# A change to a kernel

A Trainium2 kernel in raw Bass. Each change is traced through the code before it is run; then its result is given, and at the end why.

## The inputs

From the reference program:

~~~python
kernel_name = 'mk_xattn_ffn_d1_seqx_r4_78af33'
~~~

The reference program's inputs, by name, type and shape:

~~~text
x: float32 [4, 512, 512]
ctx_512: float32 [4, 512, 128]
L0_xattn_Wq: float32 [128, 128]
L0_xattn_Wk: float32 [128, 128]
L0_xattn_gamma_raw: float32 []
L0_ffn_input_ids: int32 [4, 256]
L0_ffn_gate_w: float32 [16, 512]
L0_ffn_gate_b: float32 [16]
L0_ffn_W1: float32 [16, 352, 512]
L0_ffn_W3: float32 [16, 352, 512]
L0_ffn_W2: float32 [16, 512, 352]
L0_ffn_Ws1: float32 [352, 512]
L0_ffn_Ws3: float32 [352, 512]
L0_ffn_Ws2: float32 [512, 352]
~~~

## The kernel

This version passes the check below. Parts that the changes do not touch are left out, as marked.

~~~python
from contextlib import ExitStack
import numpy as np
import concourse.bass as bass
from concourse import mybir
ALU = mybir.AluOpType
ACT = mybir.ActivationFunctionType
AX_X = mybir.AxisListType.X
F32 = mybir.dt.float32
BF16 = mybir.dt.bfloat16
I32 = mybir.dt.int32
U32 = mybir.dt.uint32
P = 128
EPS = 1e-5
HEADS = 4
TOP_K_RATIO = 0.3
CAP = 256
SEARCH_STEPS = 5
BIG = 1e30
class Count:
    def __init__(self):
        self.value = 0
    def up(self, n=1):
        self.value += n
        return self.value
# ... lines 25 to 41 left out
def build(nc, x, ctxT, WqT, WkT, gamma_raw, gateT, gate_b, W1T, W3T, W2T, Ws1T, Ws3T, Ws2T, out):
    B, N, D = x.shape
    DC = ctxT.shape[1]
    E, _, DK, I = W1T.shape
    T = B * N
    NT = N // P
    TILES = T // P
    MI = -(-I // P)
    LAST = I - (MI - 1) * P
    IP = MI * P
    HALVES = CAP // P
    COLS = E * HALVES
    KTH = max(1, int(N * TOP_K_RATIO))
    SHARED = T // CAP
# ... lines 56 to 61 stand in the diff
    out_rows = out.rearrange("b n d -> (b n) d")
    xn_rows = nc.dram_tensor("xn_rows", [T, D], F32).ap()
    turns, fills = bank_turns(B)
    with ExitStack() as ctx:
        def sb(name, shape, dt=F32):
            return ctx.enter_context(nc.sbuf_tensor(name, shape, dt))
        def sem(name):
            return ctx.enter_context(nc.semaphore(name))
        bank = {n: ctx.enter_context(nc.psum_tensor(f"bank_{n}", [P, 512], F32)) for n in ("t0", "t1", "s")}
        gu_bank = [ctx.enter_context(nc.psum_tensor(f"gu_bank{m}", [P, 512], F32)) for m in range(MI)]
        y_bank = [ctx.enter_context(nc.psum_tensor(f"y_bank{a}", [P, D], F32)) for a in range(HALVES)]
        ident = sb("ident", [P, P])
        upper = sb("upper", [P, P])
        ones = sb("ones", [P, P])
        iota_row = sb("iota_row", [P, P])
# ... lines 77 to 83 stand in the diff
        x_all = sb("x_all", [P, TILES, D])
        ctx_sb = sb("ctx_sb", [P, B, N])
        wq_sb = sb("wq_sb", [P, DC])
        wk_sb = sb("wk_sb", [P, DC])
        gate_sb = sb("gate_sb", [P, DK, E])
        w1_sb = [sb(f"w1_sb{r}", [P, DK, IP]) for r in range(3)]
        w3_sb = [sb(f"w3_sb{r}", [P, DK, IP]) for r in range(3)]
        w2_sb = [sb(f"w2_sb{r}", [P, MI, D]) for r in range(3)]
        q_sb = sb("q_sb", [P, N])
# ... lines 93 to 106 stand in the diff
        thr = sb("thr", [P, NT])
        open_rows = sb("open_rows", [P, NT])
        open_q = sb("open_q", [32, 32])
# ... lines 110 to 116 stand in the diff
        ln_a = sb("ln_a", [P, NT])
        ln_mul = sb("ln_mul", [P, NT])
        ln_add = sb("ln_add", [P, NT])
        xn = sb("xn", [P, NT, D])
# ... lines 121 to 126 stand in the diff
        best_i = sb("best_i", [P, NT, 8], U32)
        choice = sb("choice", [P, 2, NT])
        onehot = sb("onehot", [P, 2, NT, E])
        picked = sb("picked", [P, 2, NT, E])
        weight = sb("weight", [P, 2, NT])
        total = sb("total", [P, NT])
        mask = sb("mask", [P, NT, E])
        before = sb("before", [P, NT + 1, E])
        place = sb("place", [P, NT, E])
# ... lines 136 to 145 stand in the diff
        x_slots = [sb(f"x_slots{r}", [P, HALVES, D]) for r in range(2)]
        silu_g = sb("silu_g", [P, MI, CAP])
        up_u = sb("up_u", [P, MI, CAP])
        hidden = sb("hidden", [P, MI, CAP])
        y_sb = [sb(f"y_sb{r}", [P, HALVES, D]) for r in range(2)]
        wq_loaded, wk_loaded, small_loaded = sem("wq_loaded"), sem("wk_loaded"), sem("small_loaded")
        ctx_loaded = [sem(f"ctx_loaded{b}") for b in range(B)]
        x_loaded = [sem(f"x_loaded{b}") for b in range(B)]
        w13_loaded = [sem(f"w13_loaded{r}") for r in range(3)]
        w2_loaded = [sem(f"w2_loaded{r}") for r in range(3)]
        consts_ready = sem("consts_ready")
        pads_ready = sem("pads_ready")
        gamma_ready = sem("gamma_ready")
        filled = {n: sem(f"filled_{n}") for n in bank}
        drained = {n: sem(f"drained_{n}") for n in bank}
        qk_ready = sem("qk_ready")
# ... lines 162 to 170 stand in the diff
        h_ready, y_ready, y_copied, y_added = sem("h_ready"), sem("y_ready"), sem("y_copied"), sem("y_added")
        stored = [sem(f"stored{r}") for r in range(2)]
        gathered = [[sem(f"gathered{r}{a}") for a in range(HALVES)] for r in range(2)]
        scattered = sem("scattered")
        act_step, dve_step, pool_step = sem("act_step"), sem("dve_step"), sem("pool_step")
        block = ctx.enter_context(nc.Block())
        def load_expert(sp, w1, w3, w2, r):
            sp.dma_start(w1_sb[r][:, :, 0:I], w1).then_inc(w13_loaded[r], 16)
            sp.dma_start(w3_sb[r][:, :, 0:I], w3).then_inc(w13_loaded[r], 16)
            sp.dma_start(w2_sb[r][:, 0:MI - 1, :],
                         w2[0:(MI - 1) * P, :].rearrange("(c p) d -> p c d", p=P)).then_inc(w2_loaded[r], 16)
            sp.dma_start(w2_sb[r][0:LAST, MI - 1, :], w2[(MI - 1) * P:I, :]).then_inc(w2_loaded[r], 16)
        @block.sync
        def _(sp):
# ... lines 185 to 188 left out
            sp.dma_start(bias_b[:, :], gate_b.partition_broadcast(P)).then_inc(small_loaded, 16)
            sp.dma_start(gate_sb[:, :, :], gateT.rearrange("(c p) e -> p c e", p=P)).then_inc(small_loaded, 16)
            for b in range(B):
                if b:
                    sp.dma_start(ctx_sb[:, b, :], ctxT[b]).then_inc(ctx_loaded[b], 16)
                sp.dma_start(x_all[:, NT * b:NT * b + NT, :],
                             x[b].rearrange("(j p) d -> p j d", p=P)).then_inc(x_loaded[b], 16)
# ... lines 196 to 223 left out
        def _(pe):
# ... lines 225 to 244 left out
            def turn_adjacency(b):
                pe.wait_ge(adj_ready, NT * (b + 1))
                for i in range(NT):
                    dst, done = take(("adjT", b, i))
                    for j in range(NT):
                        last = nc.tensor.transpose(dst[:, j * P:(j + 1) * P], adj[:, j, i * P:(i + 1) * P], ident[:, :])
                    last.then_inc(done, 1)
            def turn_rows(dst, src):
                for c in range(DK):
                    last = nc.tensor.transpose(dst[:, c * P:(c + 1) * P], src[:, c * P:(c + 1) * P], ident[:, :])
                return last
            def batch_rows(b):
                for j in range(NT):
                    pe.wait_ge(xn_ready, NT * b + j + 1)
                    dst, done = take(("xT", b, j))
                    turn_rows(dst, xn[:, j, :]).then_inc(done, 1)
            def gate(b):
                if b == 0:
                    pe.wait_ge(small_loaded, 48)
                dst, done = take(("gate", b))
                for j in range(NT):
                    pe.wait_ge(xT_ready, NT * b + j + 1)
                    for c in range(DK):
                        last = nc.tensor.matmul(dst[:, j * E:(j + 1) * E],
                                                xT[j // 2][:, c, (j % 2) * P:(j % 2 + 1) * P], gate_sb[:, c, :],
                                                start=(c == 0), stop=(c == DK - 1))
                last.then_inc(done, 1)
            def places(b):
                pe.wait_ge(mask_ready, b + 1)
                dst, done = take(("place", b))
                nc.tensor.matmul(dst[:, 0:NT * E], upper[:, :], mask[:, :, :], start=True, stop=False)
                nc.tensor.matmul(dst[:, 0:NT * E], ones[:, :], before[:, 0:NT, :],
                                 start=False, stop=True).then_inc(done, 1)
            def slot_table(b):
                pe.wait_ge(hot_ready, b + 1)
                dst, done = take(("table", b))
                if b == 0:
                    for a in range(HALVES):
                        for e in range(E):
                            for h in range(HALVES):
# ... lines 285 to 293 stand in the diff
                for m in range(MI):
                    for w, at in ((w1_sb[s], 0), (w3_sb[s], CAP)):
                        for c in range(DK):
                            last = nc.tensor.matmul(gu_bank[m][:, at:at + CAP], w[:, c, m * P:(m + 1) * P],
                                                    xT[r][:, c, :], start=(c == 0), stop=(c == DK - 1))
                    last.then_inc(gu_ready, 1)
            def down(n, s):
                for m in range(MI):
                    pe.wait_ge(h_ready, MI * n + m + 1)
                    rows = P if m < MI - 1 else LAST
                    for a in range(HALVES):
                        if m == 0:
                            if not isinstance(n, int) or n > 0:
                                pe.wait_ge(y_copied, HALVES * n - HALVES + a + 1)
                        last = nc.tensor.matmul(y_bank[a][:, :], hidden[0:rows, m, a * P:(a + 1) * P],
                                                w2_sb[s][0:rows, m, :], start=(m == 0), stop=(m == MI - 1))
                        if m == MI - 1:
                            last.then_inc(y_ready, 1)
            def expert_rows(n, r, count):
                for a in range(HALVES):
                    pe.wait_ge(gathered[r][a], 16 * count)
# ... lines 315 to 357 left out
        def _(act):
            steps = Count()
            def chained(ins):
                ins.then_inc(act_step, 1)
                act.wait_ge(act_step, steps.up())
# ... lines 363 to 366 left out
            def attention(b):
                for name, dst, scale in (("q", q_sb, SIM_SCALE), ("k", k_sb, 1.0)):
                    src, free = given((name, b))
                    nc.scalar.activation(dst[:, :], src[:, :], ACT.Copy, scale=scale).then_inc(qk_ready, 1)
                    free_after(free)
                if b:
                    act.wait_ge(adj_added, NT * b)
                for j in range(NT):
                    src, free = given(("sim", b, j))
                    nc.scalar.activation(sim[:, j, :], src[:, :], ACT.Copy).then_inc(sim_ready, 1)
                    nc.scalar.activation(adj[:, j, :], src[:, :], ACT.Tanh, scale=0.5).then_inc(tanh_ready, 1)
# ... lines 378 to 404 stand in the diff
                    dst = xT[j // 2][:, :, (j % 2) * P:(j % 2 + 1) * P]
                    if b:
                        act.wait_ge(gu_ready, MI * (2 * b - 2 + j // 2) + MI)
                    chained(nc.scalar.activation(dst, src[:, :].rearrange("p (c t) -> p c t", c=DK), ACT.Copy))
                    act.sem_inc(xT_ready, 1)
                    act.sem_inc(free, 1)
                src, free = given(("gate", b))
                if b:
                    act.wait_ge(mask_ready, b)
                chained(nc.scalar.activation(logit[:, :, :], src[:, 0:NT * E].rearrange("p (j e) -> p j e", j=NT),
# ... lines 415 to 426 stand in the diff
                n = SHARED + 2 * i + r
                for m in range(MI):
                    act.wait_ge(gu_ready, MI * n + m + 1)
                    nc.scalar.activation(silu_g[:, m, :], gu_bank[m][:, 0:CAP], ACT.Silu).then_inc(silu_ready, 1)
                if isinstance(i, int) and i == 0:
                    act.wait_ge(stored[r], 16 * (SHARED // 2))
                else:
                    act.wait_ge(scattered, 16 * HALVES * (2 * i + r - 1))
                for a in range(HALVES):
                    act.wait_ge(y_ready, HALVES * n + a + 1)
                    nc.scalar.activation(y_sb[r][:, a, :], y_bank[a][:, :], ACT.Copy,
                                         scale=table[:, 1, bass.ds(HALVES * (2 * i + r) + a, 1)]).then_inc(y_copied, 1)
            expert(0, 0)
            expert(0, 1)
            with act.Fori(1, E // 2) as i:
                expert(i, 0)
                expert(i, 1)
# ... lines 444 to 452 stand in the diff
                return bank[which], drained[which]
            def stats(rows, mv, done):
                for j in range(NT):
                    last = nc.vector.bn_stats(bn[:, j, :], rows(j))
                chained(last)
                for j in range(NT):
                    last = nc.vector.bn_aggr(mv[:, j, :], bn[:, j, :])
                chained(last)
                dve.sem_inc(done, 1)
# ... lines 462 to 469 stand in the diff
                    nc.vector.scalar_tensor_tensor(out=dst, in0=std_s[:, :], scalar=z, in1=mv_s[:, :, 0],
# ... lines 471 to 481 stand in the diff
                        last = nc.vector.copy_predicated(bracket[:, side, :, :],
                                                         m[:, :].unsqueeze(1).to_broadcast([P, 2, NT]), probe[:, :, :])
                    chained(last)
# ... lines 485 to 533 stand in the diff
            def adjacency(b):
                dve.wait_ge(sig_ready, b + 1)
# ... lines 536 to 559 stand in the diff
                for j in range(NT):
                    last = nc.vector.max_index(best_i[:, j, :], best[:, j, :], biased[:, j, :])
                chained(last)
                chained(nc.vector.tensor_copy(choice[:, :, :], best_i[:, :, 0:2].rearrange("p j k -> p k j")))
                for k in range(2):
                    last = nc.vector.tensor_tensor(onehot[:, k, :, :],
                                                   iota_row[:, 0:E].unsqueeze(1).to_broadcast([P, NT, E]),
                                                   choice[:, k, :].unsqueeze(2).to_broadcast([P, NT, E]), ALU.is_equal)
                chained(last)
# ... lines 569 to 575 left out
                dve.sem_inc(mask_ready, 1)
# ... lines 577 to 579 left out
                for k in range(2):
                    last = nc.vector.tensor_tensor(weight[:, k, :], weight[:, k, :], total[:, :], ALU.mult)
                chained(last)
            def place_tokens(b):
                src, free = given(("place", b))
                chained(nc.vector.tensor_copy(place[:, :, :], src[:, 0:NT * E].rearrange("p (j e) -> p j e", j=NT)))
                dve.sem_inc(free, 1)
                for k in range(2):
                    last = nc.vector.tensor_tensor(picked[:, k, :, :], onehot[:, k, :, :], place[:, :, :], ALU.mult)
                chained(last)
                chained(nc.vector.tensor_reduce(slot[:, :, :], picked[:, :, :, :], AX_X, ALU.add))
                chained(nc.vector.tensor_scalar(upper_half[:, :, :], slot[:, :, :], float(P), None, ALU.is_ge))
                chained(nc.vector.scalar_tensor_tensor(out=slot[:, :, :], in0=upper_half[:, :, :], scalar=-float(P),
# ... lines 593 to 610 stand in the diff
                                                        float(CAP - 1), ALU.subtract, ALU.add))
# ... lines 612 to 621 stand in the diff
                src, free = given(("table", b))
                got = src[:, 0:3 * COLS].rearrange("p (v c) -> p v c", v=3)
                if b == 0:
                    nc.vector.tensor_copy(table[:, :, :], got)
                    chained(nc.vector.tensor_copy(spare_tab[:, :], src[:, 3 * COLS:4 * COLS]))
                    chained(nc.vector.tensor_tensor(spare_tab[:, :], spare_tab[:, :], src[:, 4 * COLS:5 * COLS], ALU.add))
                else:
                    chained(nc.vector.tensor_tensor(table[:, :, :], table[:, :, :], got, ALU.add))
                dve.sem_inc(free, 1)
            nc.vector.memset(before[:, 0, :], 0.0)
            prepare(0)
            for b in range(B):
                search(b)
                if b:
                    choose(b - 1)
                threshold(b)
                if b:
                    place_tokens(b - 1)
# ... lines 640 to 650 left out
            nc.vector.tensor_tensor(slot_token[:, :], spare_tab[:, :], table[:, 0, :], ALU.add).then_inc(table_ready, 1)
# ... lines 652 to 657 left out
            def expert(i, r, more):
                n = SHARED + 2 * i + r
                for m in range(MI):
                    dve.wait_ge(silu_ready, MI * n + m + 1)
# ... lines 662 to 672 left out
        def _(pool):
            steps = Count()
            def chained(ins):
                ins.then_inc(pool_step, 1)
                pool.wait_ge(pool_step, steps.up())
# ... lines 678 to 692 left out
            pool.sem_inc(consts_ready, 1)
            for r in range(3):
                for w in (w1_sb[r], w3_sb[r]):
                    last = nc.gpsimd.memset(w[:, :, I:IP], 0.0)
            last.then_inc(pads_ready, 1)
            def spread(b):
                pool.wait_ge(sim_stats, b + 1)
                nc.gpsimd.tensor_tensor(std_s[:, :], mv_s[:, :, 1], half_power[:, 0:NT], ALU.pow).then_inc(std_ready, 1)
            def sigmoids(b):
                if b == 0:
                    pool.wait_ge(gamma_ready, 1)
# ... lines 704 to 729 stand in the diff
                    nc.gpsimd.tensor_scalar(xn[:, j, :], x_all[:, NT * b + j, :], ln_a[:, j:j + 1],
                                            ln_add[:, j:j + 1], ALU.mult, ALU.add).then_inc(xn_ready, 1)
                pool.wait_ge(xn_ready, NT * (b + 1))
            def scores(b):
# ... lines 734 to 743 stand in the diff
                    pool.wait_ge(u_ready, MI * n + m + 1)
                    pool.wait_ge(silu_ready, MI * n + m + 1)
                    nc.gpsimd.tensor_tensor(hidden[:, m, :], silu_g[:, m, :], up_u[:, m, :],
                                            ALU.mult).then_inc(h_ready, 1)
            def add_residual(n):
                for a in range(HALVES):
                    pool.wait_ge(y_copied, HALVES * n + a + 1)
                    nc.gpsimd.tensor_tensor(y_sb[n % 2][:, a, :], y_sb[n % 2][:, a, :], x_all[:, HALVES * n + a, :],
                                            ALU.add).then_inc(y_added, 1)
            def gather(e):
                r = e % 2
                for a in range(HALVES):
                    if e >= 2:
                        pool.wait_ge(filled[f"t{a}"], fills[f"t{a}"] + e - 1)
                    at = HALVES * e + a
# ... lines 759 to 762 left out
            def scatter(e):
                for a in range(HALVES):
                    at = HALVES * e + a
                    pool.wait_ge(y_copied, HALVES * (SHARED + e) + a + 1)
                    if at:
                        pool.wait_ge(scattered, 16 * at)
                    nc.gpsimd.indirect_dma_start(
                        out=out_rows[:, :], out_offset=bass.IndirectOffsetOnAxis(ap=slot_token[:, at:at + 1], axis=0),
                        in_=y_sb[e % 2][:, a, :], in_offset=None, compute_op=ALU.add,
                    ).then_inc(scattered, 16)
# ... lines 773 to 786 stand in the diff
                    base(b + 1)
                hidden_values(2 * b + 1)
                if not more:
                    pool.wait_ge(table_ready, 1)
                    pool.wait_ge(xn_stored, 16 * B)
# ... lines 792 to 797 stand in the diff
                if e + 2 < E:
                    gather(e + 2)
                scatter(e)
_OUT = (4, 512, 512)
def kernel(x, ctx_512, L0_xattn_Wq, L0_xattn_Wk, L0_xattn_gamma_raw, L0_ffn_input_ids, L0_ffn_gate_w, L0_ffn_gate_b,
# ... lines 803 to 826 left out
    for name, a in laid.items():
        a = np.ascontiguousarray(a)
        arrays[f"in_{name}"] = a
        args.append(nc.dram_tensor(f"in_{name}", a.shape, mybir.dt.from_np(a.dtype), kind="ExternalInput").ap())
    args.append(nc.dram_tensor("out_0", _OUT, F32, kind="ExternalOutput").ap())
# ... lines 832 to 834 left out
~~~

## The check

Each version is built for the chip and then run in the instruction-level simulator with its race detector on. The run must end, and the outputs must be finite and agree with the reference within bounds. A version can fail by a data race, a semaphore race, a deadlock, NaN or inf, wrong values, a read of memory that it has not written, or a refusal by the build. The simulator fills memory that was never written with NaN and refuses most reads of bytes that still belong to an earlier tile.

## Change 1, to the kernel above

~~~diff
--- before.py
+++ after.py
@@ -56,6 +56,7 @@
     SIM_SCALE = 1.0 / (float(np.sqrt(np.float32(DC // HEADS))) * HEADS)
     Z_START, Z_LOW, Z_HIGH = 0.52, -0.3, 1.3
     COUNT_LOW, COUNT_HIGH, COUNT_AIM = 0.618 * N, 0.097 * N, KTH - 4.0
+    BY_DVE = NT // 2
     SAMPLE = N // 2
     assert DC == P and DK == D // P and T % CAP == 0 and HALVES == 2 and NT == 4 and D == N == 512
     x_rows = x.rearrange("b n d -> (b n) d")
@@ -77,7 +78,7 @@
         iota_slot = sb("iota_slot", [P, CAP], BF16)
         token_id = sb("token_id", [P, TILES])
         token_id16 = sb("token_id16", [P, HALVES], BF16)
-        half_power = sb("half_power", [P, NT * E])
+        half_power = sb("half_power", [P, NT])
         neg_half_power = sb("neg_half_power", [P, NT])
         gamma_c = sb("gamma_c", [P, 4])
         bias_b = sb("bias_b", [P, E])
@@ -93,14 +94,17 @@
         k_sb = sb("k_sb", [P, N])
         sim = sb("sim", [P, NT, N])
         adj = sb("adj", [P, NT, N])
-        junk = sb("junk", [P, NT, N], BF16)
-        below = sb("below", [P, N])
+        above = sb("above", [P, NT, N], BF16)
+        signs = sb("signs", [P, N], BF16)
+        below = [sb(f"below{r}", [P, N]) for r in range(2)]
         probe = sb("probe", [P, 2, NT])
         bracket = sb("bracket", [P, 2, 2, NT])
         is_low = sb("is_low", [P, NT], I32)
         is_high = sb("is_high", [P, NT], I32)
         step_a = sb("step_a", [P, NT])
         step_b = sb("step_b", [P, NT])
+        step_c = sb("step_c", [P, NT])
+        exact = sb("exact", [P, NT])
         need = sb("need", [P, NT])
         top8 = sb("top8", [P, NT, 8])
         pick8 = sb("pick8", [P, NT, 8])
@@ -110,7 +114,9 @@
         open_t = sb("open_t", [32, 32])
         open_i = sb("open_i", [1, 1], I32)
         bn = sb("bn", [P, NT, 6])
-        mv_x = sb("mv_x", [P, NT, 2])
+        x_sum = sb("x_sum", [P, 2, TILES])
+        x_mean = sb("x_mean", [P, NT])
+        x_var = sb("x_var", [P, NT])
         mv_s = sb("mv_s", [P, NT, 2])
         mv_y = sb("mv_y", [P, NT, 2])
         std_s = sb("std_s", [P, NT])
@@ -121,6 +127,7 @@
         xT = [sb(f"xT{r}", [P, DK, CAP]) for r in range(2)]
         logit = sb("logit", [P, NT, E])
         soft = sb("soft", [P, NT, E])
+        rough = sb("rough", [P, NT, E])
         score = sb("score", [P, NT, E])
         biased = sb("biased", [P, NT, E])
         best = sb("best", [P, NT, 8])
@@ -136,10 +143,10 @@
         slot = sb("slot", [P, 2, NT])
         upper_half = sb("upper_half", [P, 2, NT])
         column = sb("column", [P, 2, NT])
-        spare = sb("spare", [P, HALVES, E], BF16)
+        spare = sb("spare", [P, HALVES, E])
         spare_hot = sb("spare_hot", [P, HALVES, E, CAP], BF16)
-        row_hot = sb("row_hot", [P, 2 * NT, P])
-        col_hot = sb("col_hot", [P, 2 * NT, 3, COLS])
+        row_hot = sb("row_hot", [P, 2, NT, P])
+        col_hot = sb("col_hot", [P, 3, 2, NT, COLS])
         table = sb("table", [P, 3, COLS])
         spare_tab = sb("spare_tab", [P, COLS])
         slot_token = sb("slot_token", [P, COLS], I32)
@@ -162,9 +169,10 @@
         sim_ready, tanh_ready = sem("sim_ready"), sem("tanh_ready")
         sim_stats, std_ready = sem("sim_stats"), sem("std_ready")
         sig_ready, adj_ready, adj_added = sem("sig_ready"), sem("adj_ready"), sem("adj_added")
-        x_stats, base_ready = sem("x_stats"), sem("base_ready")
+        probe_ready, signs_ready = sem("probe_ready"), sem("signs_ready")
+        x_stats = sem("x_stats")
         x1_stats, xn_ready, xn_stored = sem("x1_stats"), sem("xn_ready"), sem("xn_stored")
-        soft_ready, score_ready = sem("soft_ready"), sem("score_ready")
+        soft_ready, score_ready, rough_ready = sem("soft_ready"), sem("score_ready"), sem("rough_ready")
         mask_ready, hot_ready, table_ready = sem("mask_ready"), sem("hot_ready"), sem("table_ready")
         logit_ready = sem("logit_ready")
         xT_ready, gu_ready, silu_ready, u_ready = sem("xT_ready"), sem("gu_ready"), sem("silu_ready"), sem("u_ready")
@@ -285,9 +293,10 @@
                                 at = (3 + a) * COLS + HALVES * e + h
                                 nc.tensor.matmul(dst[:, at:at + 1], spare_hot[:, a, e, h * P:(h + 1) * P],
                                                  token_id16[:, a:a + 1], start=True, stop=True)
-                for k in range(2 * NT):
-                    last = nc.tensor.matmul(dst[:, 0:3 * COLS], row_hot[:, k, :], col_hot[:, k, :, :],
-                                            start=(k == 0), stop=(k == 2 * NT - 1))
+                for k in range(2):
+                    for j in range(NT):
+                        last = nc.tensor.matmul(dst[:, 0:3 * COLS], row_hot[:, k, j, :], col_hot[:, :, k, j, :],
+                                                start=(k == j == 0), stop=(k == 1 and j == NT - 1))
                 last.then_inc(done, 1)
             def gate_up(n, r, s):
                 pe.wait_ge(xT_ready, HALVES * n + HALVES)
@@ -378,27 +387,43 @@
                     free_after(free)
             def free_after(free):
                 act.drain().then_inc(free, 1)
-            def hidden_values(n):
-                for m in range(MI):
-                    act.wait_ge(gu_ready, MI * n + m + 1)
-                    if n:
-                        act.wait_ge(h_ready, MI * (n - 1) + m + 1)
-                    nc.scalar.activation(silu_g[:, m, :], gu_bank[m][:, 0:CAP], ACT.Silu).then_inc(silu_ready, 1)
-                    nc.scalar.activation(up_u[:, m, :], gu_bank[m][:, CAP:2 * CAP], ACT.Copy).then_inc(u_ready, 1)
+            def hidden_values(n, m):
+                act.wait_ge(gu_ready, MI * n + m + 1)
+                if n:
+                    act.wait_ge(h_ready, MI * (n - 1) + m + 1)
+                nc.scalar.activation(silu_g[:, m, :], gu_bank[m][:, 0:CAP], ACT.Silu).then_inc(silu_ready, 1)
+                nc.scalar.activation(up_u[:, m, :], gu_bank[m][:, CAP:2 * CAP], ACT.Copy).then_inc(u_ready, 1)
             def result(n):
                 for a in range(HALVES):
                     act.wait_ge(y_ready, HALVES * n + a + 1)
                     if n >= 2:
                         act.wait_ge(stored[n % 2], 16 * (n // 2))
                     nc.scalar.activation(y_sb[n % 2][:, a, :], y_bank[a][:, :], ACT.Copy).then_inc(y_copied, 1)
+            def row_sums(b):
+                act.wait_ge(x_loaded[b], 16)
+                for j in range(NT):
+                    t = NT * b + j
+                    for k, f in ((0, ACT.Copy), (1, ACT.Square)):
+                        chained(nc.scalar.activation(signs[:, :], x_all[:, t, :], f, accum_out=x_sum[:, k, t:t + 1]))
+                act.sem_inc(x_stats, 1)
+            def count(b, k):
+                act.wait_ge(probe_ready, SEARCH_STEPS * b + k + 1)
+                for j in range(BY_DVE, NT):
+                    chained(nc.scalar.activation(signs[:, :], sim[:, j, :], ACT.Sign, scale=-1.0,
+                                                 bias=probe[:, 0, j:j + 1], accum_out=probe[:, 1, j:j + 1]))
+                act.sem_inc(signs_ready, 1)
             act.wait_ge(small_loaded, 48)
             chained(nc.scalar.activation(gamma_c[:, 1:2], gamma_c[:, 0:1], ACT.Tanh, scale=0.5))
             nc.scalar.activation(gamma_c[:, 2:3], gamma_c[:, 1:2], ACT.Copy, scale=-0.5, bias=0.5)
             nc.scalar.activation(gamma_c[:, 3:4], gamma_c[:, 1:2], ACT.Copy, scale=0.125,
                                  bias=0.125).then_inc(gamma_ready, 1)
             attention(0)
+            row_sums(0)
+            for k in range(SEARCH_STEPS):
+                count(0, k)
             for b in range(B):
-                if b + 1 < B:
+                more = b + 1 < B
+                if more:
                     attention(b + 1)
                 for j in range(NT):
                     src, free = given(("xT", b, j))
@@ -415,12 +440,30 @@
                                              ACT.Copy))
                 act.sem_inc(free, 1)
                 act.sem_inc(logit_ready, 1)
-                hidden_values(2 * b)
+                if more:
+                    count(b + 1, 0)
+                hidden_values(2 * b, 0)
+                if more:
+                    count(b + 1, 1)
+                hidden_values(2 * b, 1)
+                if more:
+                    count(b + 1, 2)
+                hidden_values(2 * b, 2)
                 chained(nc.scalar.activation(soft[:, :, :], logit[:, :, :], ACT.Abs))
                 chained(nc.scalar.activation(soft[:, :, :], soft[:, :, :], ACT.Exp, scale=-1.0))
                 nc.scalar.activation(soft[:, :, :], soft[:, :, :], ACT.Ln, bias=1.0).then_inc(soft_ready, 1)
+                if more:
+                    count(b + 1, 3)
+                act.wait_ge(score_ready, b + 1)
+                chained(nc.scalar.activation(rough[:, :, :], score[:, :, :], ACT.Ln))
+                nc.scalar.activation(rough[:, :, :], rough[:, :, :], ACT.Exp, scale=0.5).then_inc(rough_ready, 1)
+                if more:
+                    count(b + 1, 4)
                 result(2 * b)
-                hidden_values(2 * b + 1)
+                if more:
+                    row_sums(b + 1)
+                for m in range(MI):
+                    hidden_values(2 * b + 1, m)
                 result(2 * b + 1)
             act.wait_ge(table_ready, 1)
             def expert(i, r):
@@ -444,9 +487,13 @@
         @block.vector
         def _(dve):
             steps = Count()
+            def mark(ins):
+                ins.then_inc(dve_step, 1)
+                return steps.up()
+            def after(n):
+                dve.wait_ge(dve_step, n)
             def chained(ins):
-                ins.then_inc(dve_step, 1)
-                dve.wait_ge(dve_step, steps.up())
+                after(mark(ins))
             def given(name):
                 which, k = turns[name]
                 dve.wait_ge(filled[which], k + 1)
@@ -462,8 +509,6 @@
             def prepare(b):
                 dve.wait_ge(sim_ready, NT * (b + 1))
                 stats(lambda j: sim[:, j, 0:SAMPLE], mv_s, sim_stats)
-                dve.wait_ge(x_loaded[b], 16)
-                stats(lambda j: x_all[:, NT * b + j, :], mv_x, x_stats)
             def search(b):
                 dve.wait_ge(std_ready, b + 1)
                 for dst, z in ((probe[:, 0, :], Z_START), (bracket[:, 0, 0, :], Z_LOW), (bracket[:, 1, 0, :], Z_HIGH)):
@@ -471,11 +516,16 @@
                                                    op0=ALU.mult, op1=ALU.add)
                 nc.vector.memset(bracket[:, 0, 1, :], COUNT_LOW)
                 chained(nc.vector.memset(bracket[:, 1, 1, :], COUNT_HIGH))
+                dve.sem_inc(probe_ready, 1)
                 for k in range(SEARCH_STEPS):
-                    for j in range(NT):
-                        last = nc.vector.tensor_scalar(junk[:, j, :], sim[:, j, :], probe[:, 0, j:j + 1], None,
+                    for j in range(BY_DVE):
+                        last = nc.vector.tensor_scalar(above[:, j, :], sim[:, j, :], probe[:, 0, j:j + 1], None,
                                                        ALU.is_ge, ALU.add, accum_out=probe[:, 1, j:j + 1])
-                    chained(last)
+                    counted = mark(last)
+                    dve.wait_ge(signs_ready, SEARCH_STEPS * b + k + 1)
+                    signed = probe[:, 1, BY_DVE:NT]
+                    chained(nc.vector.tensor_scalar(signed, signed, -0.5, N / 2.0, ALU.mult, ALU.add))
+                    after(counted)
                     nc.vector.tensor_scalar(is_low[:, :], probe[:, 1, :], float(KTH), None, ALU.is_ge)
                     chained(nc.vector.tensor_scalar(is_high[:, :], probe[:, 1, :], float(KTH), None, ALU.is_lt))
                     for side, m in ((0, is_low), (1, is_high)):
@@ -485,49 +535,84 @@
                     if k == SEARCH_STEPS - 1:
                         break
                     low, high = bracket[:, 0], bracket[:, 1]
-                    chained(nc.vector.tensor_tensor(step_a[:, :], low[:, 1, :], high[:, 1, :], ALU.subtract))
+                    spread = mark(nc.vector.tensor_tensor(step_a[:, :], low[:, 1, :], high[:, 1, :], ALU.subtract))
+                    width = mark(nc.vector.tensor_tensor(step_c[:, :], high[:, 0, :], low[:, 0, :], ALU.subtract))
+                    after(spread)
                     chained(nc.vector.reciprocal(step_b[:, :], step_a[:, :]))
-                    nc.vector.tensor_tensor(step_a[:, :], high[:, 0, :], low[:, 0, :], ALU.subtract)
                     chained(nc.vector.scalar_tensor_tensor(out=step_b[:, :], in0=low[:, 1, :], scalar=COUNT_AIM,
                                                            in1=step_b[:, :], op0=ALU.subtract, op1=ALU.mult))
+                    after(width)
                     chained(nc.vector.scalar_tensor_tensor(out=step_b[:, :], in0=step_b[:, :], scalar=1.0,
-                                                           in1=step_a[:, :], op0=ALU.min, op1=ALU.mult))
+                                                           in1=step_c[:, :], op0=ALU.min, op1=ALU.mult))
                     chained(nc.vector.tensor_tensor(probe[:, 0, :], step_b[:, :], low[:, 0, :], ALU.add))
+                    dve.sem_inc(probe_ready, 1)
             def threshold(b):
-                high_t, high_count = bracket[:, 1, 0, :], bracket[:, 1, 1, :]
-                nc.vector.tensor_scalar(need[:, :], high_count, -1.0, float(KTH - 1), ALU.mult, ALU.add)
-                for j in range(NT):
-                    chained(nc.vector.tensor_scalar(below[:, :], sim[:, j, :], high_t[:, j:j + 1], -BIG,
-                                                    ALU.is_ge, ALU.mult))
-                    chained(nc.vector.tensor_tensor(below[:, :], below[:, :], sim[:, j, :], ALU.add))
-                    chained(nc.vector.max(top8[:, j, :], below[:, :]))
-                chained(nc.vector.tensor_tensor(pick8[:, :, :],
-                                                iota_row[:, 0:8].unsqueeze(1).to_broadcast([P, NT, 8]),
-                                                need[:, :].unsqueeze(2).to_broadcast([P, NT, 8]), ALU.is_equal))
-                chained(nc.vector.tensor_tensor(pick8[:, :, :], pick8[:, :, :], top8[:, :, :], ALU.mult))
-                chained(nc.vector.tensor_reduce(thr[:, :], pick8[:, :, :], AX_X, ALU.add))
-                chained(nc.vector.tensor_scalar(open_rows[:, :], need[:, :], 7.5, None, ALU.is_ge, ALU.add,
-                                                accum_out=step_a[:, 0:1]))
-                chained(nc.vector.memset(open_q[:, :], 0.0))
+                high_t = bracket[:, 1, 0, :]
+                for j in range(NT):
+                    last = nc.vector.tensor_scalar(above[:, j, :], sim[:, j, :], high_t[:, j:j + 1], None,
+                                                   ALU.is_ge, ALU.add, accum_out=exact[:, j:j + 1])
+                chained(last)
+                needed = mark(nc.vector.tensor_scalar(need[:, :], exact[:, :], -1.0, float(KTH - 1), ALU.mult, ALU.add))
+                def lowered(j):
+                    return mark(nc.vector.scalar_tensor_tensor(out=below[j % 2][:, :], in0=above[:, j, :], scalar=-BIG,
+                                                               in1=sim[:, j, :], op0=ALU.mult, op1=ALU.add))
+                def eight(j):
+                    return mark(nc.vector.max(top8[:, j, :], below[j % 2][:, :]))
+                first = [lowered(0), lowered(1)]
+                after(needed)
+                nc.vector.tensor_scalar(step_b[:, :], need[:, :], -0.5, None, ALU.is_lt)
+                opened = mark(nc.vector.tensor_scalar(step_a[:, :], need[:, :], 7.5, None, ALU.is_ge))
+                after(first[0])
+                first[0] = eight(0)
+                after(opened)
+                opened = mark(nc.vector.tensor_tensor(open_rows[:, :], step_a[:, :], step_b[:, :], ALU.add))
+                after(first[1])
+                first[1] = eight(1)
+                after(opened)
+                opened = mark(nc.vector.tensor_reduce(step_a[:, 0:1], open_rows[:, :], AX_X, ALU.add))
+                after(first[0])
+                second = [lowered(2)]
+                after(opened)
                 for q in range(4):
-                    last = nc.vector.tensor_copy(open_q[:, q:q + 1], step_a[32 * q:32 * q + 32, 0:1])
-                chained(last)
-                chained(nc.vector.transpose(open_t[:, :], open_q[:, :]))
-                chained(nc.vector.tensor_reduce(open_q[:, 0:1], open_t[:, :], AX_X, ALU.max))
-                chained(nc.vector.transpose(open_t[:, :], open_q[:, :]))
-                chained(nc.vector.tensor_reduce(open_q[0:1, 0:1], open_t[0:1, 0:4], AX_X, ALU.max))
-                chained(nc.vector.tensor_copy(open_i[:, :], open_q[0:1, 0:1]))
+                    opened = mark(nc.vector.tensor_copy(open_q[:, q:q + 1], step_a[32 * q:32 * q + 32, 0:1]))
+                after(first[1])
+                second.append(lowered(3))
+                after(opened)
+                opened = mark(nc.vector.transpose(open_t[:, :], open_q[:, :]))
+                after(second[0])
+                second[0] = eight(2)
+                after(opened)
+                opened = mark(nc.vector.tensor_reduce(open_q[:, 0:1], open_t[:, :], AX_X, ALU.max))
+                after(second[1])
+                second[1] = eight(3)
+                after(opened)
+                picking = mark(nc.vector.tensor_tensor(pick8[:, :, :],
+                                                       iota_row[:, 0:8].unsqueeze(1).to_broadcast([P, NT, 8]),
+                                                       need[:, :].unsqueeze(2).to_broadcast([P, NT, 8]), ALU.is_equal))
+                opened = mark(nc.vector.transpose(open_t[:, :], open_q[:, :]))
+                after(second[1])
+                after(picking)
+                picking = mark(nc.vector.tensor_tensor(pick8[:, :, :], pick8[:, :, :], top8[:, :, :], ALU.mult))
+                after(opened)
+                opened = mark(nc.vector.tensor_reduce(open_q[0:1, 0:1], open_t[0:1, 0:4], AX_X, ALU.max))
+                after(picking)
+                picking = mark(nc.vector.tensor_reduce(thr[:, :], pick8[:, :, :], AX_X, ALU.add))
+                after(opened)
+                opened = mark(nc.vector.tensor_copy(open_i[:, :], open_q[0:1, 0:1]))
+                after(picking)
+                after(opened)
                 rows_open = dve.value_load(open_i[0:1, 0:1], min_val=0, max_val=NT)
                 with dve.If(rows_open > 0):
+                    rest = below[0]
                     for j in range(NT):
-                        nc.vector.tensor_copy(below[:, :], sim[:, j, :])
+                        nc.vector.tensor_copy(rest[:, :], sim[:, j, :])
                         dve.drain()
                         with dve.Fori(0, (KTH - 1) // 8):
-                            nc.vector.max(top8[:, j, :], below[:, :])
+                            nc.vector.max(top8[:, j, :], rest[:, :])
                             dve.drain()
-                            nc.vector.match_replace(below[:, :], top8[:, j, :], below[:, :], -BIG)
+                            nc.vector.match_replace(rest[:, :], top8[:, j, :], rest[:, :], -BIG)
                             dve.drain()
-                        nc.vector.max(top8[:, j, :], below[:, :])
+                        nc.vector.max(top8[:, j, :], rest[:, :])
                         dve.drain()
                         nc.vector.tensor_copy(thr[:, j:j + 1], top8[:, j, (KTH - 1) % 8:(KTH - 1) % 8 + 1])
                         dve.drain()
@@ -536,24 +621,22 @@
                 for j in range(NT):
                     nc.vector.scalar_tensor_tensor(out=adj[:, j, :], in0=sim[:, j, :], scalar=thr[:, j:j + 1],
                                                    in1=adj[:, j, :], op0=ALU.is_ge, op1=ALU.mult).then_inc(adj_ready, 1)
-                dve.wait_ge(adj_ready, NT * (b + 1))
-                dve.wait_ge(base_ready, b + 1)
+            def residual(b):
                 for j in range(NT):
                     t = NT * b + j
-                    nc.vector.tensor_tensor(x_all[:, t, :], x_all[:, t, :], adj[:, j, :],
-                                            ALU.add).then_inc(adj_added, 1)
-            def residual(b):
-                dve.wait_ge(adj_added, NT * (b + 1))
-                for j in range(NT):
-                    t = NT * b + j
+                    dve.wait_ge(adj_added, NT * b + j + 1)
                     src, free = given(("adjT", b, j))
                     chained(nc.vector.tensor_tensor(x_all[:, t, :], x_all[:, t, :], src[:, :], ALU.add))
                     dve.sem_inc(free, 1)
                 stats(lambda j: x_all[:, NT * b + j, :], mv_y, x1_stats)
             def choose(b):
-                dve.wait_ge(score_ready, b + 1)
-                chained(nc.vector.tensor_tensor(biased[:, :, :], score[:, :, :],
-                                                bias_b[:, :].unsqueeze(1).to_broadcast([P, NT, E]), ALU.add))
+                dve.wait_ge(rough_ready, b + 1)
+                chained(nc.vector.reciprocal(soft[:, :, :], rough[:, :, :]))
+                chained(nc.vector.tensor_tensor(soft[:, :, :], soft[:, :, :], score[:, :, :], ALU.mult))
+                chained(nc.vector.tensor_tensor(score[:, :, :], soft[:, :, :], rough[:, :, :], ALU.add))
+                chained(nc.vector.scalar_tensor_tensor(out=biased[:, :, :], in0=score[:, :, :], scalar=0.5,
+                                                       in1=bias_b[:, :].unsqueeze(1).to_broadcast([P, NT, E]),
+                                                       op0=ALU.mult, op1=ALU.add))
                 for j in range(NT):
                     last = nc.vector.max(best[:, j, :], biased[:, j, :])
                 chained(last)
@@ -593,18 +676,18 @@
                                                        in1=slot[:, :, :], op0=ALU.mult, op1=ALU.add))
                 chained(nc.vector.scalar_tensor_tensor(out=column[:, :, :], in0=choice[:, :, :], scalar=float(HALVES),
                                                        in1=upper_half[:, :, :], op0=ALU.mult, op1=ALU.add))
-                for j in range(NT):
-                    t = NT * b + j
-                    for k in range(2):
-                        at = 2 * j + k
-                        nc.vector.tensor_scalar(row_hot[:, at, :], iota_row[:, :], slot[:, k, j:j + 1], None,
-                                                ALU.is_equal)
-                        nc.vector.tensor_scalar(col_hot[:, at, 0, :], iota_row[:, 0:COLS], column[:, k, j:j + 1],
-                                                token_id[:, t:t + 1], ALU.is_equal, ALU.mult)
-                        nc.vector.tensor_scalar(col_hot[:, at, 1, :], iota_row[:, 0:COLS], column[:, k, j:j + 1],
-                                                weight[:, k, j:j + 1], ALU.is_equal, ALU.mult)
-                        last = nc.vector.tensor_scalar(col_hot[:, at, 2, :], iota_row[:, 0:COLS],
-                                                       column[:, k, j:j + 1], None, ALU.is_equal)
+                nc.vector.tensor_tensor(row_hot[:, :, :, :],
+                                        iota_row[:, :].unsqueeze(1).unsqueeze(1).to_broadcast([P, 2, NT, P]),
+                                        slot[:, :, :].unsqueeze(3).to_broadcast([P, 2, NT, P]), ALU.is_equal)
+                each = [P, 2, NT, COLS]
+                last = nc.vector.tensor_tensor(col_hot[:, 2], iota_row[:, 0:COLS].unsqueeze(1).unsqueeze(1).to_broadcast(each),
+                                               column[:, :, :].unsqueeze(3).to_broadcast(each), ALU.is_equal)
+                chained(last)
+                tokens = token_id[:, NT * b:NT * b + NT]
+                nc.vector.tensor_tensor(col_hot[:, 0], col_hot[:, 2],
+                                        tokens.unsqueeze(1).unsqueeze(3).to_broadcast(each), ALU.mult)
+                last = nc.vector.tensor_tensor(col_hot[:, 1], col_hot[:, 2],
+                                               weight[:, :, :].unsqueeze(3).to_broadcast(each), ALU.mult)
                 if b == 0:
                     for a in range(HALVES):
                         chained(nc.vector.tensor_scalar(spare[:, a, :], place[:, a, :], token_id[:, a:a + 1],
@@ -612,10 +695,9 @@
                         chained(nc.vector.scalar_tensor_tensor(out=spare[:, a, :], in0=mask[:, a, :],
                                                                scalar=float(2 * CAP), in1=spare[:, a, :],
                                                                op0=ALU.mult, op1=ALU.add))
-                        last = nc.vector.tensor_tensor(spare_hot[:, a, :, :],
-                                                       iota_slot[:, :].unsqueeze(1).to_broadcast([P, E, CAP]),
-                                                       spare[:, a, :].unsqueeze(2).to_broadcast([P, E, CAP]),
-                                                       ALU.is_equal)
+                        for e in range(E):
+                            last = nc.vector.tensor_scalar(spare_hot[:, a, e, :], iota_slot[:, :],
+                                                           spare[:, a, e:e + 1], None, ALU.is_equal)
                 chained(last)
                 dve.sem_inc(hot_ready, 1)
             def add_table(b):
@@ -704,26 +786,36 @@
                 pool.wait_ge(tanh_ready, NT * (b + 1))
                 nc.gpsimd.tensor_scalar(adj[:, :, :], adj[:, :, :], 1.0, gamma_c[:, 3:4],
                                         ALU.add, ALU.mult).then_inc(sig_ready, 1)
-            def rstd(mv):
-                chained(nc.gpsimd.tensor_scalar(ln_a[:, :], mv[:, :, 1], EPS, 1.0, ALU.add, ALU.mult))
+            def rstd(var):
+                chained(nc.gpsimd.tensor_scalar(ln_a[:, :], var, EPS, 1.0, ALU.add, ALU.mult))
                 chained(nc.gpsimd.tensor_tensor(ln_a[:, :], ln_a[:, :], neg_half_power[:, :], ALU.pow))
             def base(b):
                 pool.wait_ge(x_stats, b + 1)
-                rstd(mv_x)
+                mine = slice(NT * b, NT * b + NT)
+                chained(nc.gpsimd.tensor_scalar(x_mean[:, :], x_sum[:, 0, mine], 1.0 / D, 0.0, ALU.mult, ALU.add))
+                chained(nc.gpsimd.tensor_tensor(x_var[:, :], x_mean[:, :], x_mean[:, :], ALU.mult))
+                chained(nc.gpsimd.tensor_scalar(ln_a[:, :], x_sum[:, 1, mine], 1.0 / D, 0.0, ALU.mult, ALU.add))
+                chained(nc.gpsimd.tensor_tensor(x_var[:, :], ln_a[:, :], x_var[:, :], ALU.subtract))
+                rstd(x_var[:, :])
                 chained(nc.gpsimd.tensor_scalar(ln_a[:, :], ln_a[:, :], gamma_c[:, 2:3], -1.0, ALU.mult, ALU.mult))
-                chained(nc.gpsimd.tensor_tensor(ln_add[:, :], mv_x[:, :, 0], ln_a[:, :], ALU.mult))
+                chained(nc.gpsimd.tensor_tensor(ln_add[:, :], x_mean[:, :], ln_a[:, :], ALU.mult))
                 chained(nc.gpsimd.tensor_scalar(ln_mul[:, :], ln_a[:, :], -1.0, 1.0, ALU.mult, ALU.add))
                 for j in range(NT):
                     t = NT * b + j
                     last = nc.gpsimd.tensor_scalar(x_all[:, t, :], x_all[:, t, :], ln_mul[:, j:j + 1],
                                                    ln_add[:, j:j + 1], ALU.mult, ALU.add)
                 chained(last)
-                pool.sem_inc(base_ready, 1)
+            def add_adjacency(b):
+                for j in range(NT):
+                    t = NT * b + j
+                    pool.wait_ge(adj_ready, t + 1)
+                    nc.gpsimd.tensor_tensor(x_all[:, t, :], x_all[:, t, :], adj[:, j, :],
+                                            ALU.add).then_inc(adj_added, 1)
             def normed(b):
                 pool.wait_ge(x1_stats, b + 1)
                 if b:
                     pool.wait_ge(xn_stored, 16 * b)
-                rstd(mv_y)
+                rstd(mv_y[:, :, 1])
                 chained(nc.gpsimd.tensor_tensor(ln_add[:, :], mv_y[:, :, 0], ln_a[:, :], ALU.mult))
                 chained(nc.gpsimd.tensor_scalar(ln_add[:, :], ln_add[:, :], -1.0, 0.0, ALU.mult, ALU.add))
                 for j in range(NT):
@@ -734,10 +826,8 @@
                 pool.wait_ge(soft_ready, b + 1)
                 if b:
                     pool.wait_ge(mask_ready, b)
-                chained(nc.gpsimd.tensor_scalar(score[:, :, :], logit[:, :, :], 0.0, 0.0, ALU.max, ALU.add))
+                chained(nc.gpsimd.tensor_scalar(score[:, :, :], logit[:, :, :], 0.0, 1e-30, ALU.max, ALU.add))
                 chained(nc.gpsimd.tensor_tensor(score[:, :, :], score[:, :, :], soft[:, :, :], ALU.add))
-                chained(nc.gpsimd.tensor_tensor(score[:, :, :], score[:, :, :],
-                                                half_power[:, :].rearrange("p (j e) -> p j e", j=NT), ALU.pow))
                 pool.sem_inc(score_ready, 1)
             def hidden_values(n):
                 for m in range(MI):
@@ -773,14 +863,15 @@
             spread(0)
             sigmoids(0)
             base(0)
+            add_adjacency(0)
             for b in range(B):
                 normed(b)
                 more = b + 1 < B
                 if more:
                     spread(b + 1)
+                if more:
+                    sigmoids(b + 1)
                 hidden_values(2 * b)
-                if more:
-                    sigmoids(b + 1)
                 scores(b)
                 add_residual(2 * b)
                 if more:
@@ -792,6 +883,8 @@
                     gather(0)
                     gather(1)
                 add_residual(2 * b + 1)
+                if more:
+                    add_adjacency(b + 1)
             for r in range(2):
                 pool.wait_ge(stored[r], 16 * (SHARED // 2))
             for e in range(E):
~~~

### Trace

1. Inventory, in order.
- Adds `BY_DVE = NT // 2` (2).
- Shrinks `half_power` to `[P, NT]`.
- Replaces `junk` with `above`, `signs` and two `below`; adds `step_c`, `exact`.
- Replaces `mv_x` with `x_sum`, `x_mean`, `x_var`; adds `rough`.
- Makes `spare` F32 and reshapes `row_hot` and `col_hot`.
- Adds `probe_ready`, `signs_ready`, `rough_ready`; drops `base_ready`.
- PE: `slot_table` loops over k, j.
- ACT: `hidden_values(n, m)`, `row_sums`, `count`, a new loop order.
- DVE: `mark`/`after`, a split count, a rewritten `threshold`, no x addition in `adjacency`, per-j waits in `residual`, a Newton step in `choose`, broadcast one-hots.
- Pool: variance from sums, `add_adjacency`, `scores` without pow, `sigmoids` moved earlier.

2. Does the smaller `half_power` leave a wide reader? `spread` reads `half_power[:, 0:NT]`, and the wide read in `scores` is deleted. Space growth is about 3.5 KiB (`signs` 1024 B, the second `below` 2048 B, small tables), and the visible large buffers stay well under the 208 KiB the Trainium skill gives in its SBUF page.

3. Table matmul. `start=(k == j == 0)` is true only at k=0, j=0, and stop only at k=1, j=3: eight matmuls, one group. Operand `col_hot[:, :, k, j, :]` is [P, 3, COLS], giving 3*COLS columns as before. Row and column tables pair by the same (k, j). Consistent.

4. Does the sign count equal the old count? `Sign(-sim + probe)` gives +1 below and -1 above. The sum is (below - above), and -0.5*sum + 256 is the count above. A tie adds one half, but `threshold` recounts exactly into `exact`, and the added `need < -0.5` flag sends an overfull row to the slow path. The arithmetic holds.

5. Ordering of `probe`. For b=0, k=0, DVE chains its memset and then increments `probe_ready` to 1; ACT waits for 1, chains j=2,3 and raises `signs_ready` to 1; DVE waits for 1. DVE writes `probe[:, 1, 0:2]` and ACT writes columns 2:4, which are disjoint. At k=4 the loop breaks before another increment, so each batch gives 5; batch 1 waits for 6 to 10 and batch 3 for up to 20. The next start write to `probe[:, 0, :]` follows the fifth `signs_ready` wait. Nothing is left unordered there.

6. Does the ACT order lock up? In loop b, `count(b+1, 0)` needs `search(b+1)`, which needs `std_ready`; Pool runs `spread(b+1)` right after `normed(b)`. Counts 1 and 2 sit between the hidden parts and need only DVE. The `score_ready` wait needs Pool `hidden_values(2b)`, fed by the three ACT parts already issued, then `scores(b)`. Its `mask_ready` wait for b is met by `choose(b-1)`. `count(b+1, 4)` follows `rough_ready`, while DVE reaches `choose(b)` after its fifth count. No cycle in these lines. The literal m = 0, 1, 2 needs MI = 3, which agrees with 3 + MI + 2 = 8 PSUM banks.

7. `row_sums(b+1)` comes after `result(2b)`; Pool `base(b+1)` waits for its `x_stats` after `add_residual(2b)`, which needs only that same result. `add_adjacency(b+1)` now follows `add_residual(2b+1)`. Could PE sit in `turn_adjacency(b+1)` before `down(2b+1)`, with both t banks full? That would be a cycle, but the PE order in lines 315 to 357 is left out. It remains a possible risk only.

8. x and adj ownership. ACT reads x before chained `x_stats`; Pool then writes `x_all` in `base` and adds adj after `adj_ready` t+1; DVE adds adjT after `adj_added` NT*b+j+1. ACT overwrites sim and adj after `adj_added` NT*b, which implies that the DVE product and the Pool read have ended. The removed DVE waits are covered by this chain.

9. Scores. Positive input is kept by 1e-30, so Ln is finite. DVE forms score/rough + rough, twice the root; `biased` multiplies by 0.5. `weight` carries the factor 2, which a normalisation by `total` cancels; its lines 577 to 579 are left out. `soft`, `rough` and `score` are rewritten for the next batch after `mask_ready`. Broadcast one-hots have three free dims and matching shapes, and `col_hot[:, 2]` is chained before it is read.

10. Threshold, the max pipeline. `lowered(0)` and `lowered(1)` use `below[0]` and `below[1]`; `lowered(2)` reuses `below[0]` after `first[0]`, the finished max 0; `lowered(3)` follows `first[1]`. `pick8` is multiplied with `top8` after `second[1]`. The marks cover each reuse.

11. Threshold, the open-row reduction. The old code had `chained(nc.vector.memset(open_q[:, :], 0.0))` before the copies, and the diff removes it. The new code writes `open_q[:, q:q + 1]` for q = 0, 1, 2, 3, that is columns 0 to 3 of a [32, 32] tensor. Then `nc.vector.transpose(open_t[:, :], open_q[:, :])` reads all 32 columns. Who writes columns 4 to 31? The reduction writes `open_q[:, 0:1]` and `open_q[0:1, 0:1]`, both in column 0. The printed DVE prologue clears only `before[:, 0, :]`. No added line clears `open_q`, and the removed memset was its only visible full writer. Left-out lines 678 to 692 might hold another clear, though the former per-batch memset would have made it redundant.

12. Effect at b=0. The first transpose reads 28 never-written columns per row, filled with NaN, and puts them in rows 4 to 31 of `open_t`. The following max reads these rows and writes NaN into `open_q[4:32, 0]`. After the second transpose only `open_t[0:1, 0:4]` is used, and it is valid, so the final `open_i` would be right on silicon. The check however refuses reads of unwritten memory, and this one is met on every schedule.

13. Weighing. The certain fault on the printed lines is the first `transpose` of `open_q` in `threshold(0)`, before any output exists. The PE order of step 7 is only possible and would bite later. The forecast is a stop on a never-written read, which may show itself as the NaN fill met on the way.

Verdict before the run: it reads memory that it has not written, or goes out of bounds (chance of passing: 13 in 100).

### Result

The version read memory that it had not written, or went out of bounds.

~~~text
RuntimeError: Attempt to read data for sbuf tensor open_q (id: 52) accessed memory that's partially uninitialized
~~~

## Trying a fix

Step 11 found this fault. The message's partially uninitialized `open_q` is columns 4 to 31, read by the first `transpose`. A repair must write the whole tensor first. One chained clear in the Vector prologue suffices, since later writes only touch columns 0 to 3.

~~~diff
--- before.py
+++ after.py
@@ -712,4 +712,5 @@
                 dve.sem_inc(free, 1)
             nc.vector.memset(before[:, 0, :], 0.0)
+            chained(nc.vector.memset(open_q[:, :], 0.0))
             prepare(0)
             for b in range(B):
~~~

The clear ends before `prepare(0)`, so every `transpose` of `open_q` reads written bytes, and columns 4 to 31 stay zero in all batches. `chained` adds one increment and one counted step, so the marks stay aligned; no space is added. The remaining risk is a fault hidden until now, above all the order of PE in lines 315 to 357 against the later `add_adjacency`, which step 7 left open. Chance of passing: 83 in 100.

The patched version passed the check.

The run confirms that the clear suffices under the simulator and the check met no further fault; the patched version was not run on a chip. The patch cures the fault and keeps the change whole. "must write the whole tensor first" is too strong: clearing columns 4 to 31 would do. Another place is `threshold`, before the copies.

## Why change 1 failed

The rule comes from the check: a read like that of this Vector `transpose` is refused if any byte it covers was never written, even where the result does not depend on that byte. Before the change, a chained memset in `threshold` ran ahead of the copies in every batch.

On a chip the result would likely be unharmed (not run): the unwritten bytes end in places that the final reduction does not read.

The trace in hindsight. Step 11 decided it, by asking who writes the remaining columns, and step 12 followed the bytes rightly to an unused place. Step 7 left open a cycle through the PE order in left-out lines; the patched version passes with that order unchanged, so the simulator met no such deadlock. Step 11's doubt, a clear in left-out lines, is settled by the message. Step 6 inferred MI = 3 from the three literal calls and the bank count, and step 9 took the cancelling of the factor 2 from left-out lines; the pass is in keeping with both.

To carry over. When a rewrite drops a write to a tensor, compare the bytes that are still written before each later read with the full extent of that read, even if the extra bytes never reach the result.
